# A change to a kernel

A Trainium2 kernel in raw Bass. Each change is traced through the code before it is run; then its result is given, and at the end why.

## The inputs

The reference program's inputs, by name, type and shape:

~~~text
x: float32 [16, 56, 512]
ctx_4096: float32 [16, 1500, 512]
L0_attn_norm_w: float32 [512]
L0_attn_in_proj_w: float32 [18560, 512]
L0_attn_conv_w: float32 [10240, 4]
L0_attn_conv_b: float32 [10240]
L0_attn_dt_bias: float32 [128]
L0_attn_A_log: float32 [128]
L0_attn_Dp: float32 [128]
L0_attn_gnorm_w: float32 [8192]
L0_attn_out_proj_w: float32 [512, 8192]
L0_ffn_W_base: float32 [512, 512]
L0_ffn_b_base: float32 [512]
L0_ffn_W_router: float32 [8, 512]
L0_ffn_lora_A: float32 [8, 16, 512]
L0_ffn_lora_B: float32 [8, 512, 16]
~~~

## The kernel

This version passes the check below. Parts that the changes do not touch are left out, as marked.

~~~python
import concourse.bass as bass
from concourse import mybir
from contextlib import ExitStack
f32 = mybir.dt.float32
f32r = mybir.dt.float32r
ALU = mybir.AluOpType
ACT = mybir.ActivationFunctionType
AX = mybir.AxisListType
P = 128
SEQS, LEN, DM = 16, 56, 512
TOK = SEQS * LEN
PAD = 64
PAIRS = SEQS // 2
HALF = TOK // 2
KT = DM // P
TT = TOK // P
# ... lines 17 to 38 left out
def layer_kernel(nc, A):
    ctx = ExitStack()
    with ctx:
        def sb(name, shape, dt=f32, stack=ctx):
            return stack.enter_context(nc.sbuf_tensor(name, shape, dt))
        def pb(name, shape):
            return ctx.enter_context(nc.psum_tensor(name, shape, f32))
        def sem(name):
            return ctx.enter_context(nc.semaphore(name))
        acc = sb("acc", [P, TT, DM])
        ident = sb("ident", [P, P])
# ... lines 50 to 83 left out
        causal_hi = sb("causal_hi", [P, LEN], f32, mix)
        wo_hi = sb("wo_hi", [P, 4, DM], f32r, mix)
        wo_lo = sb("wo_lo", [P, 4, DM], f32r, mix)
        y_hi = sb("y_hi", [P, 4, TOK], f32r, mix)
        y_lo = sb("y_lo", [P, 4, TOK], f32r, mix)
        part = sb("part", [P, TT, DM], f32, mix)
        gnorm = sb("gnorm", [P, GROUPS * CT], f32, mix)
        norm_w = sb("norm_w", [P, KT], f32, mix)
# ... lines 92 to 103 left out
        ssq = sb("ssq", [P, TT], f32, mix)
        spare = part[:].rearrange("p t d -> p (t d)")
        cs_all, dt_all = spare[:, 0:SEQS * PAD], spare[:, SEQS * PAD:2 * SEQS * PAD]
        mix.close()
# ... lines 108 to 125 stand in the diff
            nmax=1, esum=1, rsum=1, mv2=2, var2=1, rstd2=1, mv3=2, var3=1, rstd3=1,
            lg=8, nlm=1, le=8, lsum=1, lr=1, pr=8, v1=1, k1=8, km1=1, oh1=8, p2=8, v2=1, k2=8, km2=1,
            sel=8, top=8, tsum=1, tr=1, wgt=8, st2=6, st3=6)
        smalls = sb("smalls", [P, sum(widths.values())], f32, att)
        S, at = {}, 0
        for n, k in widths.items():
            S[n], at = smalls[:, at:at + k], at + k
        att.close()
        bank = pb("bank", [P, 8, 512])
# ... lines 135 to 138 left out
        turn = bank[:, 4, :]
        pv = bank[:, 5, :]
        ffn = bank[:, 6, :]
        misc = bank[:, 7, :]
        cs_dram = nc.dram_tensor("cs_scratch", (2, HEADS, PAIRS, LEN), f32).ap()
        names = """params_loaded dtw_loaded consts_set pool_step sqs_done ms0_set r0_set h_scaled
            hT_done h_evac_hi h_evac_lo dtw_hi dtw_lo dt_proj dt_act dt_dve cs_stored cst_done cst_evac
# ... lines 146 to 152 stand in the diff
            hw_done hw_tr hw_evac ffn_done ffn_read var3_done rstd3_done out_ready dstep""".split()
        s = {n: sem(n) for n in names}
        w_loaded = [sem(f"w_loaded{i}") for i in range(3)]
        wo_loaded = [sem(f"wo_loaded{i}") for i in range(2)]
# ... lines 157 to 163 stand in the diff
                if per * g + k > 0:
                    eng.wait_ge(semaphore, per * g + k)
            else:
                eng.wait_ge(semaphore, g * per + k)
# ... lines 168 to 175 left out
        def bank_seqs(t):
            return t.rearrange("p h (b i) -> p (h b) i", i=PAD)[:, :, 0:LEN]
        def every_other(ap, b):
            return ap.rearrange("p (q b) i -> p b q i", b=2)[:, b]
        def real(ap):
            return ap.rearrange("p (b i) -> p b i", b=SEQS)[:, :, 0:LEN]
# ... lines 182 to 186 left out
        LAST = GROUPS - 1
        last_bank = (0, 1, 2, 3, 6, 7, 5)
        def wait_unit(eng, unit):
            eng.wait_ge(unit_loaded[slot_of(unit)], 32 * (unit // RING + 1) + 16 * (unit // KR == PAIRS - 1))
# ... lines 191 to 197 stand in the diff
        block = ctx.enter_context(nc.Block())
        def over_groups(eng, body):
            for g in range(GROUPS):
                body(g)
        @block.sync
        def _(sp):
            x = A["x"].rearrange("(t p) d -> p t d", p=P)
            for i, (lo, hi) in enumerate(((0, 2), (2, 4), (4, TT))):
                sp.dma_start(part[:, lo:hi, :], x[:, lo:hi, :]).then_inc(x_loaded[i], 16)
            sp.dma_start(wo_raw[:, 0, :], A["w_dt"]).then_inc(s["dtw_loaded"], 16)
            for dst, src in ((norm_w[:], A["norm_w"]), (dt_bias[:], A["dt_bias"]), (a_log[:], A["a_log"]),
                             (conv_w[:], A["conv_w"].rearrange("p (t k) -> p t k", k=TAPS)),
                             (conv_b[:], A["conv_b"]), (gnorm[:], A["gnorm"]),
                             (skip[0:HD, :], A["skip"][0:1, :].broadcast_to([HD, GROUPS * CT])),
                             (skip[HD:P, :], A["skip"][1:2, :].broadcast_to([HD, GROUPS * CT]))):
                sp.dma_start(dst, src).then_inc(s["params_loaded"], 16)
            def load_w(g, idx):
                if not w_exists(g, idx):
                    return
                wait(sp, s["w_low"], WT, g, idx - 2)
                sp.dma_start(w_raw[:, idx % 3, :], A["w_in"][g * WT + idx, :, :]
                             ).then_inc(w_loaded[idx % 3], 16)
            def load_wo(g, c):
                if not within(g, c):
                    return
                wait(sp, s["wo_low"], CT, g, c - 1)
                if isinstance(g, int) and g == 0 and c == 0:
                    sp.wait_ge(s["dtw_lo"], 1)
                sp.dma_start(wo_raw[:, c % 2, :], A["w_out"][g * CT + c, :, :]).then_inc(wo_loaded[c % 2], 16)
            def load_cs(g, c):
                if not within(g, c):
                    return
                wait(sp, s["m_done"], CT, g, c - 3)
                for half in range(2):
                    src = cs_dram[half, bass.ds(g * 16 + 2 * c, 2), :, :].rearrange("h p i -> (h p i)")
                    sp.dma_start(decay[PAD * half:PAD * half + LEN, c % 4, :],
                                 src.unsqueeze(0).broadcast_to([LEN, TOK])).then_inc(cs_loaded[c % 4], 16)
            for idx in range(2):
                load_w(0, idx)
            sp.dma_start(acc[:], x).then_inc(s["residual_loaded"], 16)
            for idx in range(2, 8):
                load_w(0, idx)
            sp.wait_ge(s["cs_all_set"], 1)
# ... lines 241 to 244 left out
            sp.wait_ge(s["cs_stored"], 32)
            sp.wait_ge(s["zeroed"], 1)
            for c in range(3):
                load_cs(0, c)
            def group(g):
                for st in range(CT):
# ... lines 251 to 257 left out
                    if g == LAST and st == CT - 1:
                        sp.wait_ge(s["cb_done"], GROUPS)
                        sp.wait_ge(s["d_done"], GROUPS * CT)
                        sp.wait_ge(s["m_done"], GROUPS * CT - 2)
                        load_unit(0)
                    load_wo(g, st)
            rows = A["context"].rearrange("s p n -> (s p) n")
            def load_unit(unit):
                r, slot = unit % KR, slot_of(unit)
                for q in range(2):
                    first = (2 * (unit // KR) + q) * KP
                    spans = ((0, P),) if first + P <= SEQS * KP else ((0, 112), (112, KP))
                    for lo, hi in spans:
                        sp.dma_start(piece(unit)[lo:hi, q, :],
                                     rows[first + lo:first + hi, r * UNIT:(r + 1) * UNIT]
                                     ).then_inc(unit_loaded[slot], 16)
            over_groups(sp, group)
            sp.wait_ge(s["silu_done"], GROUPS * 10)
            sp.wait_ge(s["m_done"], GROUPS * CT)
            load_unit(1)
            sp.wait_ge(s["yres_done"], GROUPS * CT)
            load_unit(2)
            sp.wait_ge(s["outb_done"], GROUPS * TT)
            for unit in range(KR, RING):
# ... lines 282 to 288 stand in the diff
                sp.dma_start(dst, src).then_inc(s["ffn_loaded"], 16)
            for u in range(PAIRS):
                if 1 <= u < PAIRS - 1:
                    for r in range(KR):
# ... lines 293 to 299 stand in the diff
            g_ = nc.gpsimd
            g_.memset(ones[:], 1.0)
            g_.memset(epsc[:], -0.5)
            g_.memset(ident[:], 0.0).then_inc(s["pool_step"], 1)
            g_.memset(causal[:], 1.0)
            g_.memset(causal_hi[:], 1.0).then_inc(s["pool_step"], 1)
            pool.wait_ge(s["pool_step"], 2)
            g_.affine_select(out=ident[:], in_=ident[:], compare_op=ALU.not_equal, fill=1.0, base=0,
                             pattern=[[-1, P]], channel_multiplier=1)
            for mask, base in ((causal, 0), (causal_hi, PAD)):
                last = g_.affine_select(out=mask[:], in_=mask[:], compare_op=ALU.is_ge, fill=0.0, base=base,
                                        pattern=[[1, LEN]], channel_multiplier=-1)
            last.then_inc(s["consts_set"], 1)
            g_.memset(spread[:], 0.0).then_inc(s["pool_step"], 1)
            pool.wait_ge(s["consts_set"], 1)
            pool.wait_ge(s["pool_step"], 3)
            for q in range(2):
                last = g_.tensor_copy(spread[:, PAD * q:PAD * q + LEN], ident[:, LEN * q:LEN * (q + 1)])
            last.then_inc(s["spread_set"], 1)
            g_.memset(decay[:].rearrange("p a n -> p (a n)"), 0.0)
            g_.memset(bmat[:], 0.0)
            for e in range(EXP):
                g_.memset(order[:, e:e + 1], float(EXP - e))
            g_.memset(cmat[:], 0.0).then_inc(s["zeroed"], 1)
            for i, (lo, hi) in enumerate(((0, 4), (4, TT))):
                pool.wait_ge(s["ms0_set"], i + 1)
                g_.tensor_tensor(r0[:, lo:hi], ms0[:, lo:hi], epsc[:, lo:hi], ALU.pow).then_inc(s["r0_set"], 1)
            def split_low(g, idx):
# ... lines 328 to 332 left out
                g_.tensor_tensor(w_lo[:, slot, :], w_raw[:, slot, :], w_hi[:, slot, :].bitcast(f32),
                                 ALU.subtract).then_inc(s["w_low"], 1)
            pool.wait_ge(s["h_scaled"], TT)
            pool.wait_ge(s["dtw_hi"], 1)
            g_.tensor_tensor(wo_lo[:, 0, :], wo_raw[:, 0, :], wo_hi[:, 0, :].bitcast(f32),
                             ALU.subtract).then_inc(s["dtw_lo"], 1)
# ... lines 339 to 341 left out
            g_.tensor_tensor(acc[:], acc[:], acc[:], ALU.add).then_inc(s["residual_set"], 1)
            def y_low(g, c):
# ... lines 344 to 346 left out
                g_.tensor_tensor(y_lo[:, c % 4, :], yg[:, c % 2, :], y_hi[:, c % 4, :].bitcast(f32),
                                 ALU.subtract).then_inc(s["y_low"], 1)
            def add_squares(g, c):
# ... lines 350 to 352 left out
                g_.tensor_tensor(out=sqsum[:], in0=sq[:], in1=sqsum[:], op=ALU.add).then_inc(s["sqsum_done"], 1)
            def group_rms(g):
                wait(pool, s["ms_done"], 1, g, 0)
                g_.tensor_tensor(rg[:], ms[:], epsc[:], ALU.pow).then_inc(s["rg_done"], 1)
# ... lines 357 to 371 left out
            def ln1_scale(t):
                pool.wait_ge(s["ln1_var"], 2 * t + 2)
                g_.tensor_tensor(rstd1[:, t:t + 1], var1[:, t:t + 1], epsc[:, 0:1], ALU.pow).then_inc(s["ln1_pool"], 1)
                pool.wait_ge(s["ln1_pool"], t + 1)
                g_.tensor_tensor(shift1[:, t:t + 1], nmean1[:, t:t + 1], rstd1[:, t:t + 1],
                                 ALU.mult).then_inc(s["ln1_rstd"], 1)
            ln1_scale(0)
            pool.wait_ge(s["p_done"], GROUPS * CT)
            pool.wait_ge(s["m_done"], GROUPS * CT)
# ... lines 381 to 388 stand in the diff
                    at, end = lo + LEN * q, lo + LEN * (q + 1)
# ... lines 390 to 403 stand in the diff
            load_x1(1)
            def rstd2(u):
                pool.wait_ge(s["var2_done"], u + 1)
                g_.tensor_tensor(S["rstd2"], S["var2"], epsc[:, 0:1], ALU.pow).then_inc(s["rstd2_done"], 1)
            def rstd3(u):
# ... lines 409 to 431 stand in the diff
            pool.wait_ge(s["last_stored"], 32)
        @block.scalar
        def _(act):
            a = nc.scalar.activation
            for t in range(TT):
# ... lines 437 to 439 left out
                a(sq[:, 0:DM], part[:, t, :], ACT.Square, accum_out=ssq0[:, t:t + 1]).then_inc(s["sqs_done"], 1)
            act.wait_ge(s["params_loaded"], 16 * 8)
            act.wait_ge(s["dtw_loaded"], 16)
            a(wo_hi[:, 0, :], wo_raw[:, 0, :], ACT.Copy).then_inc(s["dtw_hi"], 1)
            def split_high(g, idx):
# ... lines 445 to 448 left out
                a(w_hi[:, idx % 3, :], w_raw[:, idx % 3, :], ACT.Copy).then_inc(s["w_high"], 1)
            split_high(0, 0)
            split_high(0, 1)
            for r, n in ((0, 4), (1, 3)):
                for k in range(KT):
                    i = 2 * k + r
                    act.wait_ge(s["hT_done"], KT * r + k + 1)
                    a(h_hi[:, k, r * 512:r * 512 + n * P], [proj[0], proj[1], yt, ob][i // 2][:, i % 2, 0:n * P],
                      ACT.Copy, scale=norm_w[:, k:k + 1]).then_inc(s["h_evac_hi"], 1)
            act.wait_ge(s["dt_proj"], 1)
            a(seqs(yg[:, 0, :]), bank_seqs(proj[1]), ACT.Identity,
              bias=dt_bias[:, 0:1]).then_inc(s["dt_act"], 1)
# ... lines 461 to 466 left out
            a(yg[:, 1, :], yg[:, 1, :], ACT.Ln, bias=1.0).then_inc(s["dt_act"], 1)
            def dt_token_major(i):
                act.wait_ge(s["cst_done"], i + 1)
                dst = (cs_j if i < 2 else dt_j)[:, 4 * (i % 2):4 * (i % 2) + 4, :]
                a(dst, bank[:, (4, 5, 7, 6)[i], :].rearrange("p (q h) -> p q h", q=4),
                  ACT.Copy).then_inc(s["cst_evac"], 1)
# ... lines 473 to 477 left out
            def silu(g, m, dst):
# ... lines 479 to 481 left out
                a(real(dst), seqs(conv[:, m % 2, :]), ACT.Silu).then_inc(s["silu_done"], 1)
# ... lines 483 to 491 left out
            def y_high(g, c):
# ... lines 493 to 496 left out
                a(y_hi[:, c % 4, :], yg[:, c % 2, :], ACT.Copy).then_inc(s["y_high"], 1)
# ... lines 498 to 506 left out
            def wo_high(g, c):
# ... lines 508 to 511 left out
                a(wo_hi[:, c % 4, :], wo_raw[:, c % 2, :], ACT.Copy,
                  scale=gnorm[:, bass.ds(g * CT + c, 1)]).then_inc(s["wo_high"], 1)
# ... lines 514 to 522 left out
            def group(g, steps=CT):
                live = has_group(g)
                first = isinstance(g, int) and g == 0
                for st in range(steps):
# ... lines 527 to 539 left out
                    if live:
# ... lines 541 to 555 left out
                        if first and st == 0:
                            act.wait_ge(s["dt_dve"], 5)
                            a(real(cs_all), seqs(sq[:]), ACT.Copy).then_inc(s["cs_all_set"], 1)
# ... lines 559 to 578 left out
                        if st == 5:
                            if first:
                                act.wait_ge(s["cs_stored"], 32)
                            for t in range(TT):
                                wait(act, s["outa_done"], TT, g, t + 1)
                                wait(act, s["sum_done"], TT, g, 0)
                                a(part[:, t, :], ob[:, t % 2, :], ACT.Copy).then_inc(s["outa_evac"], 1)
# ... lines 586 to 596 left out
            def queries(u):
                act.wait_ge(s["q_tr"], u + 1)
                act.wait_ge(s["s_mm"], 2 * u)
                src = turn.rearrange("p (k t) -> p k t", k=KT)
                for c in range(4):
                    for row in range(4):
                        last = a(qT[SQ * row:SQ * (row + 1), :, c, :], src[SQ * c:SQ * (c + 1)], ACT.Copy)
                last.then_inc(s["q_set"], 1)
            def first_queries():
                act.wait_ge(s["q_tr"], 1)
# ... lines 607 to 609 left out
                src = turn.rearrange("p (k t) -> p k t", k=KT)
                for half in range(2):
                    ks = slice(2 * half, 2 * half + 2)
                    for c in range(4):
                        for row in range(4):
                            last = a(qT[SQ * row:SQ * (row + 1), ks, c, :], src[SQ * c:SQ * (c + 1), ks], ACT.Copy)
                        if half == 0 or c < 3:
                            last.then_inc(s["q0_part"], 1)
                last.then_inc(s["q_set"], 1)
            def router_exp(u):
                act.wait_ge(s["lg_done"], u + 1)
# ... lines 621 to 627 stand in the diff
                at_least(act, s["z2_done"], u)
                a(probs[:].rearrange("p j (a i) -> p a j i", i=SQ), scores.rearrange("p a (j i) -> p a j i", i=SQ),
                  ACT.Exp, bias=S["nmax"], accum_out=S["esum"]).then_inc(s["exps_done"], 1)
            def probs_evac(u, r):
                act.wait_ge(s["pT_tr"], KR * u + r + 1)
                at_least(act, s["v_mm"], KR * (u - 1) + r + 1)
                a(probsT[:, KB * r:KB * (r + 1), :], bank[:, r, :].rearrange("p (j t) -> p j t", j=KB),
                  ACT.Copy).then_inc(s["pT_evac12"], 1)
# ... lines 636 to 638 left out
            for u in range(PAIRS):
                if u >= 1:
                    x2_evac(u - 1)
                probs_exp(u)
                if u >= 1:
                    router_exp(u - 1)
                probs_evac(u, 1)
                probs_evac(u, 2)
                if u + 1 < PAIRS:
# ... lines 648 to 657 stand in the diff
            v = nc.vector
            v.memset(hid[:].rearrange("p a n -> p (a n)"), 0.0)
            keep = sqsum[:]
            v.memset(keep, 1.0).then_inc(s["dt_dve"], 1)
            dve.wait_ge(s["dt_dve"], 1)
            v.memset(keep.rearrange("p (b i) -> p b i", i=LEN)[:, :, 0:1], 0.0)
            dve.wait_ge(s["zeroed"], 1)
            v.tensor_reduce(own[:], ident[:].rearrange("p (i a) -> p a i", a=SUB), AX.X, ALU.add)
            v.tensor_copy(causal[PAD:P, :], causal_hi[PAD:P, :]).then_inc(s["dstep"], 1)
            dve.wait_ge(s["dstep"], 1)
            for i, (lo, hi) in enumerate(((0, 4), (4, TT))):
                dve.wait_ge(s["sqs_done"], hi)
                v.tensor_scalar(ms0[:, lo:hi], ssq0[:, lo:hi], 1.0 / DM, RMS_EPS, ALU.mult,
                                ALU.add).then_inc(s["ms0_set"], 1)
# ... lines 672 to 675 left out
            for r, n in ((0, 4), (1, 3)):
                for k in range(KT):
                    i = 2 * k + r
                    dve.wait_ge(s["h_evac_hi"], KT * r + k + 1)
                    v.scalar_tensor_tensor(out=h_lo[:, k, r * 512:r * 512 + n * P],
# ... lines 681 to 683 left out
                                           op0=ALU.mult, op1=ALU.subtract).then_inc(s["h_evac_lo"], 1)
            dve.wait_ge(s["hT_done"], 8)
            v.memset(spare[:, 0:2 * SEQS * PAD], 0.0).then_inc(s["dt_dve"], 1)
            dve.wait_ge(s["dt_act"], 5)
            dve.wait_ge(s["dt_dve"], 2)
            v.scalar_tensor_tensor(out=real(dt_all), in0=seqs(yg[:, 0, :]), scalar=0.0,
                                   in1=seqs(yg[:, 1, :]), op0=ALU.max, op1=ALU.add).then_inc(s["dt_dve"], 1)
# ... lines 691 to 693 left out
            def running_sum():
                dve.wait_ge(s["dt_dve"], 4)
                v.tensor_tensor_scan(sq[:], keep, yg[:, 0, :], 0.0, ALU.mult, ALU.add).then_inc(s["dt_dve"], 1)
            def taps(g, idx, col, m):
                dst, src = seqs(conv[:, m % 2, :]), bank_seqs(proj[idx % 2])
                for sh in range(1, TAPS):
# ... lines 700 to 703 left out
                    v.scalar_tensor_tensor(out=dst[:, :, sh:LEN], in0=src[:, :, 0:LEN - sh],
                                           scalar=conv_w[:, bass.ds(col, 1), TAPS - 1 - sh],
                                           in1=dst[:, :, sh:LEN], op0=ALU.mult,
                                           op1=ALU.add).then_inc(s["conv_tap"], 1)
# ... lines 708 to 727 left out
            def wo_low(g, c):
                if not within(g, c):
                    return
                wait(dve, s["wo_high"], CT, g, c + 1)
                v.scalar_tensor_tensor(out=wo_lo[:, c % 4, :], in0=wo_raw[:, c % 2, :],
                                       scalar=gnorm[:, bass.ds(g * CT + c, 1)],
                                       in1=wo_hi[:, c % 4, :].bitcast(f32), op0=ALU.mult,
                                       op1=ALU.subtract).then_inc(s["wo_low"], 1)
# ... lines 736 to 747 left out
            def differences(g, c):
# ... lines 749 to 752 left out
                v.tensor_tensor(t, t, bc(cs_j[:, :, bass.ds(g * 16 + 2 * c, 2)].rearrange("p q h -> p h q"), 3, LEN),
                                ALU.subtract).then_inc(s["d_done"], 1)
# ... lines 755 to 768 left out
            def group_squares(g):
# ... lines 770 to 774 left out
                v.tensor_reduce(ssq[:], picked[:], AX.X, ALU.add).then_inc(s["ss_summed"], 1)
                wait(dve, s["ss_summed"], 1, g, 0)
                v.tensor_scalar(ms[:], ssq[:], 1.0 / (CT * P), RMS_EPS, ALU.mult, ALU.add).then_inc(s["ms_done"], 1)
            def add_output(g, t):
# ... lines 779 to 784 left out
                v.tensor_tensor(part[:, t, :], ob[:, (t + 1) % 2, :], part[:, t, :],
                                ALU.add).then_inc(s["psum_added"], 1)
                wait(dve, s["psum_added"], TT, g, t - TT + 1)
                v.scalar_tensor_tensor(out=acc[:, t, :], in0=part[:, t, :], scalar=rg[:, t:t + 1],
                                       in1=acc[:, t, :], op0=ALU.mult, op1=ALU.add).then_inc(s["sum_done"], 1)
            def last_halves(t):
# ... lines 791 to 793 left out
                v.tensor_tensor(part[:, t, :], bank[:, last_bank[t], :], part[:, t, :],
                                ALU.add).then_inc(s["psum_added"], 1)
            def last_sum(t):
                dve.wait_ge(s["psum_added"], LAST * TT + t + 1)
                dve.wait_ge(s["rg_done"], GROUPS)
                v.scalar_tensor_tensor(out=acc[:, t, :], in0=part[:, t, :], scalar=rg[:, t:t + 1],
                                       in1=acc[:, t, :], op0=ALU.mult, op1=ALU.add).then_inc(s["sum_done"], 1)
# ... lines 801 to 811 left out
            def norm1_stats(t):
                dve.wait_ge(s["sum_done"], (GROUPS - 1) * TT + t + 1)
                v.bn_stats(stats[:], acc[:, t, :]).then_inc(s["ln1_step"], 1)
# ... lines 815 to 817 left out
                v.tensor_scalar(var1[:, t:t + 1], mv1[:, t, 1:2], LN_EPS, None, ALU.add).then_inc(s["ln1_var"], 1)
# ... lines 819 to 865 left out
            v.tensor_tensor(y_lo[:, 3, :], yg[:, 1, :], y_hi[:, 3, :].bitcast(f32),
                            ALU.subtract).then_inc(s["y_low_last"], 1)
# ... lines 868 to 887 left out
            def link(ins):
                ins.then_inc(s["dstep"], 1)
                steps[0] += 1
                dve.wait_ge(s["dstep"], steps[0])
            def score_max(u):
                dve.wait_ge(s["s_mm"], 2 * (u + 1))
                at_least(dve, s["exps_done"], u)
                v.tensor_reduce(S["nmax"], scores, AX.XY, ALU.max, negate=True).then_inc(s["nmax_done"], 1)
            def probs_evac(u):
                dve.wait_ge(s["pT_tr"], KR * u + 1)
                at_least(dve, s["v_mm"], KR * (u - 1) + 1)
                v.tensor_copy(probsT[:, 0:KB, :], bank[:, 0, :].rearrange("p (j t) -> p j t", j=KB)
                              ).then_inc(s["pT_evac0"], 1)
            def norm2_sum(u):
# ... lines 902 to 909 stand in the diff
                link(v.bn_stats(S["st2"], x2[:, u % 2, :]))
                link(v.bn_aggr(S["mv2"], S["st2"]))
                v.tensor_scalar(S["var2"], S["mv2"][:, 1:2], LN_EPS, None, ALU.add).then_inc(s["var2_done"], 1)
            def norm2_apply(u):
# ... lines 914 to 919 stand in the diff
                v.tensor_reduce(S["nlm"], S["lg"], AX.X, ALU.max, negate=True).then_inc(s["lg_done"], 1)
            def route(u):
                dve.wait_ge(s["le_done"], u + 1)
                link(v.reciprocal(S["lr"], S["lsum"]))
                link(v.tensor_scalar(S["pr"], S["le"], S["lr"], None, ALU.mult))
                link(v.tensor_reduce(S["v1"], S["pr"], AX.X, ALU.max))
                link(v.scalar_tensor_tensor(out=S["k1"], in0=S["pr"], scalar=S["v1"], in1=order[:],
                                            op0=ALU.is_equal, op1=ALU.mult))
                link(v.tensor_reduce(S["km1"], S["k1"], AX.X, ALU.max))
                link(v.tensor_scalar(S["oh1"], order[:], S["km1"], None, ALU.is_equal))
                link(v.scalar_tensor_tensor(out=S["p2"], in0=S["oh1"], scalar=-4.0, in1=S["pr"], op0=ALU.mult,
                                            op1=ALU.add))
                link(v.tensor_reduce(S["v2"], S["p2"], AX.X, ALU.max))
                link(v.scalar_tensor_tensor(out=S["k2"], in0=S["p2"], scalar=S["v2"], in1=order[:],
                                            op0=ALU.is_equal, op1=ALU.mult))
                link(v.tensor_reduce(S["km2"], S["k2"], AX.X, ALU.max))
                link(v.scalar_tensor_tensor(out=S["sel"], in0=order[:], scalar=S["km2"], in1=S["oh1"],
                                            op0=ALU.is_equal, op1=ALU.add))
                link(v.tensor_tensor(S["top"], S["sel"], S["pr"], ALU.mult))
                link(v.tensor_reduce(S["tsum"], S["top"], AX.X, ALU.add))
                link(v.reciprocal(S["tr"], S["tsum"]))
                link(v.tensor_scalar(S["wgt"], S["top"], S["tr"], LORA_SCALE, ALU.mult, ALU.mult))
                v.tensor_tensor(hw.rearrange("p (e r) -> p e r", r=RANK),
                                misc[:, 0:P].rearrange("p (e r) -> p e r", r=RANK), bc(S["wgt"], 2, RANK),
                                ALU.mult).then_inc(s["hw_done"], 1)
            def hw_evac(u):
                dve.wait_ge(s["hw_tr"], u + 1)
                v.tensor_copy(hwT, misc[:, 0:P]).then_inc(s["hw_evac"], 1)
# ... lines 948 to 962 stand in the diff
                if u >= 1:
                    norm2_stats(u - 1)
                if 2 <= u < PAIRS:
                    norm3_sum(u - 2)
# ... lines 967 to 969 left out
                    norm3_sum(u - 2)
                if u >= 2:
                    norm3_stats(u - 2)
                    norm3_apply(u - 2)
# ... lines 974 to 979 stand in the diff
                    route_logits(u - 1)
                if following:
                    keys_part(u + 1, 2 if u >= 1 else 0, 0)
                if u < PAIRS:
# ... lines 984 to 1008 left out
        def _(pe):
            mm, tr = nc.tensor.matmul, nc.tensor.transpose
# ... lines 1011 to 1020 left out
            def product(out, hi, lo, as_scaled=False):
                for k in range(KT):
                    if as_scaled:
                        pe.wait_ge(s["h_evac_lo"], max(KT + k + 1, KT + 2))
# ... lines 1025 to 1033 left out
            def dt_token_major(i):
                pe.wait_ge(s["cs_all_set"], 1)
# ... lines 1036 to 1075 left out
            def out_product(t, b, g, done):
                for c in range(4):
                    if t == 0 and c in (0, 3):
                        wait(pe, s["y_low"], CT, g, done - (c == 0))
                        wait(pe, s["wo_low"], CT, g, done - (c == 0))
# ... lines 1081 to 1093 left out
            def sum_last_squares():
                pe.wait_ge(s["yres_done"], GROUPS * CT)
                pe.wait_ge(s["sqsum_done"], 7 * LAST + CT - 3)
                for n, squares in enumerate((sqsum, sq, sq_last)):
                    if n:
                        pe.wait_ge(s["sq_done"], LAST * CT + CT - 2 + n)
                    for i in range(P // SUB):
                        last = mm(bank[SUB * i:SUB * (i + 1), 4, 0:TT * SUB].rearrange("p (t a) -> p t a", a=SUB),
# ... lines 1102 to 1104 left out
            def last_part(t, c):
                tok = slice(t * P, (t + 1) * P)
                for i, (y, w) in enumerate(((y_hi, wo_hi), (y_hi, wo_lo), (y_lo, wo_hi))):
                    last = mm(bank[:, last_bank[t], :], y[:, c % 4, tok], w[:, c % 4, :], start=(c == 4 and i == 0),
                              stop=(c == 7 and i == 2))
                return last
            def last_ready(c):
                wait(pe, s["wo_low"], CT, LAST, c + 1)
                if c == CT - 1:
                    pe.wait_ge(s["y_low_last"], 1)
# ... lines 1115 to 1124 stand in the diff
                pe.wait_ge(s["ss_picked"], GROUPS)
                pe.wait_ge(s["spread_set"], 1)
                for k in range(KT):
                    last = mm(turn[:, k * P:(k + 1) * P], acc[:, 0, k * P:(k + 1) * P], spread[:],
                              start=True, stop=True)
                last.then_inc(s["q_tr"], 1)
# ... lines 1131 to 1221 left out
            def score_first():
# ... lines 1223 to 1225 left out
                for c in range(4):
                    pe.wait_ge(s["q0_part"], c + 1)
# ... lines 1228 to 1231 left out
                for c in range(4):
                    if c < 3:
                        pe.wait_ge(s["q0_part"], 5 + c)
# ... lines 1235 to 1239 left out
            def turn_x2(u):
                pe.wait_ge(s["x2_done"], u + 1)
                if u == 0:
                    pe.wait_ge(s["psum_added"], GROUPS * TT)
                at_least(pe, s["hw_evac"], u)
                for k in range(KT):
                    last = tr(misc[:, k * P:(k + 1) * P], x2[:, u % 2, k * P:(k + 1) * P], ident[:])
                last.then_inc(s["x2_tr"], 1)
# ... lines 1248 to 1258 left out
                        turn_x2(u - 1)
                    last = score_block(b)
                    if b % 8 == 7:
                        last.then_inc(s["s_mm"], 1)
# ... lines 1263 to 1275 stand in the diff
            def lora(u):
                pe.wait_ge(s["hw_evac"], u + 1)
                mm(ffn, hwT, wlb[:], start=False, stop=True).then_inc(s["ffn_done"], 1)
            def turn_probs(u, r):
                if r == 0:
                    pe.wait_ge(s["exps_done"], u + 1)
                for j in range(KB):
                    last = tr(bank[:, r, j * P:(j + 1) * P], probs[:, KB * r + j, :], ident[:])
                last.then_inc(s["pT_tr"], 1)
            def values(u, r):
                wait_unit(pe, KR * u + r)
                if r == 0:
                    at_least(pe, s["z2_done"], u)
# ... lines 1289 to 1293 left out
                for j in range(KB):
                    for q in range(2):
                        last = mm(pv[PAD * q:PAD * (q + 1), :], probsT[0:KP, KB * r + j, PAD * q:PAD * (q + 1)],
                                  piece(KR * u + r)[0:KP, q, j * DM:(j + 1) * DM],
# ... lines 1298 to 1321 left out
def layouts(inputs):
# ... lines 1323 to 1337 left out
    w_base = flat("L0_ffn_W_base").reshape(DM, KT, P).transpose(2, 1, 0).reshape(P, KT * DM)
# ... lines 1339 to 1373 left out
~~~

## The check

Each version is built for the chip and then run in the instruction-level simulator with its race detector on. The run must end, and the outputs must be finite and agree with the reference within bounds. A version can fail by a data race, a semaphore race, a deadlock, NaN or inf, wrong values, a read of memory that it has not written, or a refusal by the build. The simulator fills memory that was never written with NaN and refuses most reads of bytes that still belong to an earlier tile.

## Change 1, to the kernel above

~~~diff
--- before.py
+++ after.py
@@ -108,18 +108,23 @@
         att = ExitStack()
         keysT = sb("keysT", [P, 2, NB, KJ, SQ], f32, att)
         ring_a = sb("ring_a", [P, KR, 2, UNIT], f32, att)
-        x1p = sb("x1p", [P, 3, DM], f32, att)
+        x1p = sb("x1p", [P, 2, DM], f32, att)
         qT = sb("qT", [P, KT, 4, P], f32, att)
         ring_b = sb("ring_b", [P, RING - KR, 2, UNIT], f32, att)
         probs = sb("probs", [P, KJ, P], f32, att)
         probsT = probs
         x2 = sb("x2", [P, 2, DM], f32, att)
         x2T = sb("x2T", [P, KT, P], f32, att)
-        wbT = sb("wbT", [P, KT, DM], f32, att)
+        x2hi = sb("x2hi", [P, KT - 1, P], f32r, att)
+        x2lo = sb("x2lo", [P, KT - 1, P], f32r, att)
+        wb_hi = sb("wb_hi", [P, KT - 1, DM], f32r, att)
+        with ExitStack() as raw:
+            wb_raw = sb("wb_raw", [P, KT - 1, DM], f32, raw)
+        wb_lo = sb("wb_lo", [P, KT - 1, DM], f32r, att)
+        wb_end = sb("wb_end", [P, DM], f32, att)
         waT = sb("waT", [P, KT, P + EXP], f32, att)
         wlb = sb("wlb", [P, DM], f32, att)
         bias = sb("bias", [P, DM], f32, att)
-        z3 = sb("z3", [P, 2, DM], f32, att)
         hw = sb("hw", [P, P], f32, att)[:]
         hwT = sb("hwT", [P, P], f32, att)[:]
         widths = dict(
@@ -146,7 +151,7 @@
             w_high w_low w_used tap0_done conv_tap silu_done gate_done t_done hd_done y_done yres_done
             p_done y_high y_low sq_done sqsum_done d_done abs_done exp_done m_done cb_done cbm_done
             ss_done ss_picked ss_summed ms_done rg_done outa_done outa_evac outb_done psum_added sum_done
-            wo_high wo_low zeroed z3_set last_stored cs_all_set y_low_last q0_part spread_set
+            wo_high wo_low zeroed z3_set last_stored wb_high wb_low x2hi_set x2lo_set cs_all_set y_low_last q0_part spread_set
             residual_loaded residual_set ln1_step ln1_pool ln1_var ln1_rstd x1_set ffn_loaded x1p_zero
             q_tr q_set lowest_set kT_set s_mm v_mm nmax_done exps_done pT_tr pT_evac0 pT_evac12
             z2_done var2_done rstd2_done x2_done x2_tr x2_evac route_done lg_done le_done
@@ -157,7 +162,7 @@
         cs_loaded = [sem(f"cs_loaded{i}") for i in range(4)]
         unit_loaded = [sem(f"unit_loaded{i}") for i in range(RING)]
         x_loaded = [sem(f"x_loaded{i}") for i in range(3)]
-        x1_loaded = [sem(f"x1_loaded{i}") for i in range(3)]
+        x1_loaded = [sem(f"x1_loaded{i}") for i in range(2)]
         stored = [sem(f"stored{i}") for i in range(2)]
         def wait(eng, semaphore, per, g, k):
             if isinstance(g, int):
@@ -191,7 +196,7 @@
         def x1_pieces(u):
             return sum(1 + ((2 * u + q) * LEN // P != ((2 * u + q + 1) * LEN - 1) // P) for q in range(2))
         def x1_landed(u):
-            return 16 * sum(x1_pieces(k) for k in range(u % 3, u + 1, 3))
+            return 16 * sum(x1_pieces(k) for k in range(u % 2, u + 1, 2))
         def at_least(eng, semaphore, value):
             if value > 0:
                 eng.wait_ge(semaphore, value)
@@ -282,7 +287,8 @@
                 load_unit(unit)
             sp.wait_ge(s["sum_done"], GROUPS * TT)
             sp.wait_ge(s["q_tr"], 1)
-            for dst, src in ((wbT[:], A["w_base"].rearrange("p (k n) -> p k n", k=KT)),
+            for dst, src in ((wb_raw[:], A["w_base"].rearrange("p (k n) -> p k n", k=KT)[:, 0:KT - 1]),
+                             (wb_end[:], A["w_base"].rearrange("p (k n) -> p k n", k=KT)[:, KT - 1]),
                              (waT[:], A["w_a"].rearrange("p (k n) -> p k n", k=KT)),
                              (wlb[:], A["w_b"]),
                              (bias[:], A["b_base"].broadcast_to([P, DM]))):
@@ -293,7 +299,7 @@
                         sp.wait_ge(s["v_mm"], KR * (u - 1) + r + 1)
                         load_unit(KR * (u + 1) + r)
             sp.wait_ge(s["out_ready"], PAIRS)
-            sp.dma_start(A["out"][(2 * PAIRS - 2) * LEN:(2 * PAIRS - 1) * LEN, :], z3[0:LEN, (PAIRS - 1) % 2, :]
+            sp.dma_start(A["out"][(2 * PAIRS - 2) * LEN:(2 * PAIRS - 1) * LEN, :], x2[0:LEN, (PAIRS - 1) % 2, :]
                          ).then_inc(s["last_stored"], 16)
         @block.gpsimd
         def _(pool):
@@ -381,8 +387,8 @@
             pool.wait_ge(s["hd_done"], 2 * GROUPS * CT)
             g_.memset(x1p[:].rearrange("p a d -> p (a d)"), 0.0).then_inc(s["x1p_zero"], 1)
             def load_x1(u):
-                at_least(pool, s["z2_done"], u - 2)
-                at_least(pool, s["q_tr"], u - 2)
+                at_least(pool, s["z2_done"], u - 1)
+                at_least(pool, s["q_tr"], u - 1)
                 lo, hi = 2 * LEN * u, 2 * LEN * (u + 1)
                 pool.wait_ge(s["x1_set"], (hi - 1) // P + 1)
                 for q in range(2):
@@ -390,14 +396,14 @@
                     row = PAD * q
                     while at < end:
                         n = min(end, (at // P + 1) * P) - at
-                        g_.dma_start(x1p[row:row + n, u % 3, :], acc[at % P:at % P + n, at // P, :]
-                                     ).then_inc(x1_loaded[u % 3], 16)
+                        g_.dma_start(x1p[row:row + n, u % 2, :], acc[at % P:at % P + n, at // P, :]
+                                     ).then_inc(x1_loaded[u % 2], 16)
                         at, row = at + n, row + n
             def store(u):
                 pool.wait_ge(s["out_ready"], u + 1)
                 for q in range(2):
                     g_.dma_start(A["out"][(2 * u + q) * LEN:(2 * u + q + 1) * LEN, :],
-                                 z3[PAD * q:PAD * q + LEN, u % 2, :]).then_inc(stored[u % 2], 16)
+                                 x2[PAD * q:PAD * q + LEN, u % 2, :]).then_inc(stored[u % 2], 16)
             pool.wait_ge(s["x1p_zero"], 1)
             load_x1(0)
             ln1_scale(1)
@@ -409,23 +415,28 @@
                 pool.wait_ge(s["var3_done"], u + 1)
                 g_.tensor_tensor(S["rstd3"], S["var3"], epsc[:, 0:1], ALU.pow).then_inc(s["rstd3_done"], 1)
             def add_bias(u):
-                pool.wait_ge(s["x2_done"], u + 1)
-                at_least(pool, stored[u % 2], 32 * (u // 2))
+                pool.wait_ge(s["x2_tr"], u + 1)
                 if u == 0:
-                    pool.wait_ge(s["ffn_loaded"], 64)
-                g_.tensor_tensor(z3[:, u % 2, :], x2[:, u % 2, :], bias[:], ALU.add).then_inc(s["z3_set"], 1)
+                    pool.wait_ge(s["ffn_loaded"], 80)
+                g_.tensor_tensor(x2[:, u % 2, :], x2[:, u % 2, :], bias[:], ALU.add).then_inc(s["z3_set"], 1)
+            def base_low():
+                pool.wait_ge(s["wb_high"], 1)
+                g_.tensor_tensor(wb_lo[:], wb_raw[:], wb_hi[:].bitcast(f32),
+                                 ALU.subtract).then_inc(s["wb_low"], 1)
             for u in range(PAIRS + 1):
                 if u >= 1:
                     rstd2(u - 1)
+                if 1 <= u < PAIRS - 1:
+                    load_x1(u + 1)
                 if u >= 2:
                     rstd3(u - 2)
                     store(u - 2)
+                if u == 1:
+                    base_low()
                 if u >= 1:
                     add_bias(u - 1)
                 if u + 2 < TT:
                     ln1_scale(u + 2)
-                if u < PAIRS - 2:
-                    load_x1(u + 2)
             rstd3(PAIRS - 1)
             for i in range(2):
                 pool.wait_ge(stored[i], 32 * (PAIRS // 2 - i))
@@ -621,7 +632,11 @@
                 a(S["le"], S["lg"], ACT.Exp, bias=S["nlm"], accum_out=S["lsum"]).then_inc(s["le_done"], 1)
             def x2_evac(u):
                 act.wait_ge(s["x2_tr"], u + 1)
-                a(x2T[:], misc.rearrange("p (k t) -> p k t", k=KT), ACT.Copy).then_inc(s["x2_evac"], 1)
+                at_least(act, s["ffn_done"], u)
+                src = misc.rearrange("p (k t) -> p k t", k=KT)
+                a(x2T[:], src, ACT.Copy).then_inc(s["x2_evac"], 1)
+                act.wait_ge(s["x2_evac"], u + 1)
+                a(x2hi[:], x2T[:, 0:KT - 1, :], ACT.Copy).then_inc(s["x2hi_set"], 1)
             def probs_exp(u):
                 act.wait_ge(s["nmax_done"], u + 1)
                 at_least(act, s["pT_tr"], KR * u)
@@ -648,10 +663,13 @@
                     queries(u + 1)
                 if u + 2 < TT:
                     first_norm(u + 2)
+                if u == 0:
+                    act.wait_ge(s["ffn_loaded"], 80)
+                    a(wb_hi[:], wb_raw[:], ACT.Copy).then_inc(s["wb_high"], 1)
             x2_evac(PAIRS - 1)
             router_exp(PAIRS - 1)
             act.wait_ge(s["out_ready"], PAIRS)
-            act.dma_start(A["out"][(2 * PAIRS - 1) * LEN:2 * PAIRS * LEN, :], z3[PAD:PAD + LEN, (PAIRS - 1) % 2, :]
+            act.dma_start(A["out"][(2 * PAIRS - 1) * LEN:2 * PAIRS * LEN, :], x2[PAD:PAD + LEN, (PAIRS - 1) % 2, :]
                           ).then_inc(s["last_stored"], 16)
         @block.vector
         def _(dve):
@@ -902,8 +920,9 @@
                 dve.wait_ge(s["exps_done"], u + 1)
                 link(v.reciprocal(S["rsum"], S["esum"]))
                 dve.wait_ge(s["v_mm"], KR * (u + 1))
-                dve.wait_ge(x1_loaded[u % 3], x1_landed(u))
-                v.scalar_tensor_tensor(out=x2[:, u % 2, :], in0=pv, scalar=S["rsum"], in1=x1p[:, u % 3, :],
+                at_least(dve, stored[u % 2], 32 * (u // 2))
+                dve.wait_ge(x1_loaded[u % 2], x1_landed(u))
+                v.scalar_tensor_tensor(out=x2[:, u % 2, :], in0=pv, scalar=S["rsum"], in1=x1p[:, u % 2, :],
                                        op0=ALU.mult, op1=ALU.add).then_inc(s["z2_done"], 1)
             def norm2_stats(u):
                 dve.wait_ge(s["z2_done"], u + 1)
@@ -914,6 +933,12 @@
                 dve.wait_ge(s["rstd2_done"], u + 1)
                 v.tensor_scalar(x2[:, u % 2, :], x2[:, u % 2, :], S["mv2"][:, 0:1], S["rstd2"], ALU.subtract,
                                 ALU.mult).then_inc(s["x2_done"], 1)
+            def x2_low(u):
+                dve.wait_ge(s["x2_evac"], u + 1)
+                dve.wait_ge(s["x2hi_set"], u + 1)
+                at_least(dve, s["ffn_done"], u)
+                v.tensor_tensor(x2lo[:], x2T[:, 0:KT - 1, :], x2hi[:].bitcast(f32),
+                                ALU.subtract).then_inc(s["x2lo_set"], 1)
             def route_logits(u):
                 dve.wait_ge(s["route_done"], u + 1)
                 link(v.tensor_copy(S["lg"], misc[:, P:P + EXP]))
@@ -948,15 +973,15 @@
             def norm3_sum(u):
                 dve.wait_ge(s["ffn_done"], u + 1)
                 dve.wait_ge(s["z3_set"], u + 1)
-                v.tensor_tensor(z3[:, u % 2, :], ffn, z3[:, u % 2, :], ALU.add).then_inc(s["ffn_read"], 1)
+                v.tensor_tensor(x2[:, u % 2, :], ffn, x2[:, u % 2, :], ALU.add).then_inc(s["ffn_read"], 1)
             def norm3_stats(u):
                 dve.wait_ge(s["ffn_read"], u + 1)
-                link(v.bn_stats(S["st3"], z3[:, u % 2, :]))
+                link(v.bn_stats(S["st3"], x2[:, u % 2, :]))
                 link(v.bn_aggr(S["mv3"], S["st3"]))
                 v.tensor_scalar(S["var3"], S["mv3"][:, 1:2], LN_EPS, None, ALU.add).then_inc(s["var3_done"], 1)
             def norm3_apply(u):
                 dve.wait_ge(s["rstd3_done"], u + 1)
-                v.tensor_scalar(z3[:, u % 2, :], z3[:, u % 2, :], S["mv3"][:, 0:1], S["rstd3"], ALU.subtract,
+                v.tensor_scalar(x2[:, u % 2, :], x2[:, u % 2, :], S["mv3"][:, 0:1], S["rstd3"], ALU.subtract,
                                 ALU.mult).then_inc(s["out_ready"], 1)
             for u in range(PAIRS + 1):
                 following = 1 <= u + 1 < PAIRS
@@ -974,6 +999,8 @@
                 if following and u >= 1:
                     keys_part(u + 1, 0, 0)
                     keys_part(u + 1, 1, 0)
+                if u >= 1:
+                    x2_low(u - 1)
                 if u < PAIRS:
                     score_max(u)
                 if u >= 1:
@@ -1115,10 +1142,10 @@
                 else:
                     wait(pe, s["y_low"], CT, LAST, c + 1)
             def turn_queries(u):
-                pe.wait_ge(x1_loaded[u % 3], x1_landed(u))
+                pe.wait_ge(x1_loaded[u % 2], x1_landed(u))
                 pe.wait_ge(s["q_set"], u)
                 for k in range(KT):
-                    last = tr(turn[:, k * P:(k + 1) * P], x1p[:, u % 3, k * P:(k + 1) * P], ident[:])
+                    last = tr(turn[:, k * P:(k + 1) * P], x1p[:, u % 2, k * P:(k + 1) * P], ident[:])
                 last.then_inc(s["q_tr"], 1)
             def turn_first_queries():
                 pe.wait_ge(s["x1_set"], 1)
@@ -1263,13 +1290,22 @@
             def feed_forward(u):
                 pe.wait_ge(s["x2_evac"], u + 1)
                 if u == 0:
-                    pe.wait_ge(s["ffn_loaded"], 64)
+                    pe.wait_ge(s["ffn_loaded"], 80)
                 for k in range(KT):
                     last = mm(misc[:, 0:P + EXP], x2T[:, k, :], waT[:, k, :], start=(k == 0), stop=(k == KT - 1))
                 last.then_inc(s["route_done"], 1)
                 at_least(pe, s["ffn_read"], u)
-                for k in range(KT):
-                    mm(ffn, x2T[:, k, :], wbT[:, k, :], start=(k == 0), stop=False)
+                mm(ffn, x2T[:, KT - 1, :], wb_end[:], start=True, stop=False)
+                pe.wait_ge(s["x2hi_set"], u + 1)
+                for k in range(KT - 1):
+                    mm(ffn, x2hi[:, k, :], wb_hi[:, k, :], start=False, stop=False)
+                if u == 0:
+                    pe.wait_ge(s["wb_low"], 1)
+                for k in range(KT - 1):
+                    mm(ffn, x2hi[:, k, :], wb_lo[:, k, :], start=False, stop=False)
+                pe.wait_ge(s["x2lo_set"], u + 1)
+                for k in range(KT - 1):
+                    mm(ffn, x2lo[:, k, :], wb_hi[:, k, :], start=False, stop=False)
             def turn_hw(u):
                 pe.wait_ge(s["hw_done"], u + 1)
                 tr(misc[:, 0:P], hw, ident[:]).then_inc(s["hw_tr"], 1)
~~~

### Trace

1. The hunks, in order.
- Allocation: `x1p` goes from three slots to two. `wbT` becomes `wb_hi`, `wb_lo`, `wb_end`, with `wb_raw` on a nested stack. `x2hi` and `x2lo` are new, and `z3` goes.
- Names: `wb_high wb_low x2hi_set x2lo_set` appear; `x1_loaded` has two semaphores and `x1_landed` counts modulo 2.
- SP: five weight loads instead of four; the final store reads `x2`.
- Pool: `load_x1` uses `u % 2` and thresholds `u - 1`, and moves to after `rstd2`. `store` and `add_bias` use `x2`; `base_low` is new.
- ACT: `x2_evac` gains two waits and a second copy; `wb_hi` is written at the end of trip 0; the final store changes.
- DVE: `norm2_sum` waits on `stored`; `x2_low` is new; norm3 works in `x2`.
- PE: `turn_queries` uses modulo 2; `feed_forward` accumulates one fp32 product and nine f32r products in bank 6.

2. Space and aliasing. Old bytes per partition: `x1p` 6144, `wbT` 8192, `z3` 4096, together 18432. New: 4096 + 1536 + 1536 + 6144 + 6144 + 2048 = 21504. Growth is 3072 bytes. Several dimensions are in omitted lines, so the total cannot be formed. `wb_raw` and `wb_lo` are both 6144 bytes, allocated one after the other once `raw` closes, so a stack allocator gives them one address.

3. Is that overlay ordered? The DMA writes `wb_raw`. ACT runs `act.wait_ge(s["ffn_loaded"], 80)`, copies into `wb_hi` and increments `wb_high`. Pool waits `wb_high` >= 1, then subtracts from `wb_raw` into `wb_lo`. The input and output elements coincide one for one, and each Q7 core handles the same partitions on both sides. PE reads `wb_lo` only after `wb_low` >= 1. Five DMAs at 16 make 80, and all three waits say 80. The names closed under `raw` are not read after `wb_low`.

4. Does PE see `wb_hi` before its first product? PE waits `x2hi_set` >= 1. That increment belongs to ACT trip 1, after the `wb_hi` copy of trip 0 in ACT's strict FIFO. The Trainium skill's page "TensorE: Matmul & The Clock Gate" gives ACT a strict FIFO, so the later copy's completion follows the earlier one.

5. The `x1p` slots. `load_x1(0)` and `load_x1(1)` run before the loop with no threshold. In the loop `1 <= u < 7` loads pairs 2 to 7, so all eight load. `load_x1(2)` overwrites slot 0: `z2_done` >= 1 covers `norm2_sum(0)`, and `q_tr` >= 1 the first queries, which read `acc`. `load_x1(3)` needs 2 and 2: `turn_queries(1)` and `norm2_sum(1)`. `load_x1(7)` needs 6 and 6, which release pair 5. The count on `x1_loaded[u % 2]` cannot be met by a later pair, because that pair is issued only after both waiters of the earlier pair passed.

6. Is the moved load able to block? `load_x1(2)` at Pool trip 1 needs `x1_set` >= 335 // 128 + 1 = 3; `ln1_scale(2)` ran at trip 0. Pair 3 needs 4 with scale 3 from trip 1; pair 4 needs 5; pair 6 needs 7 with scale 6 from trip 4, loaded at trip 5. The load for pair u + 1 now follows `rstd2(u - 1)`, which needs `norm2_stats(u - 1)` and so `values(u - 1)`. A cycle would need PE to issue `turn_queries(u + 1)` before `values(u - 1)`. The PE loop is left out; the printed `turn_x2(u - 1)` inside the scores of u already requires those values, and no printed line puts the queries ahead of them.

7. `x2` taking over the role of `z3`. `norm2_apply(u)` writes, then PE transposes with increment `x2_tr`. `add_bias(u)` waits `x2_tr` >= u + 1, so PE's read is over before Pool overwrites. `norm3_sum` waits `z3_set`, adds bank 6 in place, and stats and apply follow. The store waits `out_ready`. Reuse: `norm2_sum(2)` waits `stored[0]` >= 32, which is `store(0)` with two DMAs; `norm2_sum(3)` waits `stored[1]` >= 32; `norm2_sum(7)` waits 96, stores 1, 3 and 5. Per "DMA: Bandwidth & Descriptors" in the Trainium skill, only the full multiple of 16 shows that a transfer has landed, and these thresholds are full counts.

8. Does that wait deadlock? DVE trip u issues `norm3_apply(u - 2)` before `norm2_sum(u)`. Pool trip u issues `rstd3(u - 2)` and `store(u - 2)` before `add_bias(u - 1)`. For u = 2, `rstd3(0)` needs `var3_done` 1, which needs `z3_set` 1 from Pool trip 1, already issued. For u = 7 the same order holds with pair 5. The final pair 7 is stored by SP and ACT from slot 1 after `out_ready` 8; Pool's own final thresholds, 128 and 96, match stores 0 to 6.

9. `x2T`, `x2hi`, `x2lo`. ACT writes `x2T`, waits its own `x2_evac` >= u + 1, then writes `x2hi`. DVE waits both and writes `x2lo`. On the next pair, ACT waits `ffn_done` >= u before overwriting. `lora(u - 1)` follows `pe.wait_ge(s["x2lo_set"], u)` in PE order, so DVE's reads of `x2T` and `x2hi` are also behind it. DVE's own `ffn_done` wait protects `x2lo`.

10. Could the new `ffn_done` wait close a cycle? For trips 2 to 7, DVE runs `norm3_sum(u - 2)`, which waits `ffn_done` >= u - 1, before score work of that trip; ACT's `x2_evac(u - 1)` wants the same value. `lora(u - 2)` needs `router_exp(u - 2)`, issued by ACT one trip earlier. At trip 8, `x2_evac(7)` wants 7, and `router_exp(6)` was issued in trip 7.

11. Could `x2_low` close one? It stands before `score_max(u)` and needs only `turn_x2(u - 1)` and ACT's first item of the trip. ACT's `probs_exp(u)`, waiting for `nmax_done`, stands after `x2_evac(u - 1)`. In front of it on DVE stand the key parts for u + 1; their waits are left out. For pair 0, PE also wants `wb_low`: Pool reaches `base_low` after `rstd2(0)` and `load_x1(2)`, neither needing `feed_forward(0)`.

12. Operands and arithmetic. f32r tiles are written by ACT copy, DVE subtract and Pool subtract; Pool touches no PSUM. Shapes are 128 by 128 and 128 by 512, one bank. Only `x2T[:, KT - 1]` times `wb_end` carries `start=True`; the rest add across the full bank and `lora` stops the group. Indices 0 to 2 receive hi·hi, hi·lo and lo·hi, index 3 the full fp32 product. The missing lo·lo term is tiny. Nothing is counted twice.

13. Shifted overlays on the old `mix` area. `qT` and `ring_b` sit 2048 bytes lower, `waT` 7168 higher. Weight loads wait for `sum_done` complete and `q_tr`; `ring_b` waits for `outb_done` complete. The exact neighbours are in omitted lines, so this part stays open without evidence of a conflict.

14. Weighing. No printed line yields a fault. The open risks are the 3072 extra bytes, the shifted overlays and the unseen PE order. The riskiest new access is Pool's in-place write into `x2`, closed by `pool.wait_ge(s["x2_tr"], u + 1)`. The forecast is a pass, with a build refusal for space or an overlay race as the remaining ways to fail.

Verdict before the run: it passes the check (chance of passing: 80 in 100).

### Result

The version passed the check. It also gave the right result on a Trainium2 chip.

## Why change 1 passed

A near version failed with a data race:

~~~text
PsumBankConflict: PSUM bank conflict (core 0): PE WRITE(bank) and the earlier Activation READ(bank) both use PSUM bank 7, partitions 0-31, and nothing orders them: the earlier instruction is Activation instruction #827 and engine PE is only synchronized with Activation instructions through #826.
Prior Instruction I-3764 : ACT Activation out=[dt.float32r@x2hi_set:[[384, 128], [1, 384]]] in=[dt.float32@bank_set+3584:[[4096, 128], [1, 384]], 0, 1, 0] func=ActivationFunctionType.Copy  update:S[x2hi_set]++1
[cut]
~~~

From that version to this one:

~~~diff
--- before.py
+++ after.py
@@ -636,5 +636,6 @@
                 src = misc.rearrange("p (k t) -> p k t", k=KT)
                 a(x2T[:], src, ACT.Copy).then_inc(s["x2_evac"], 1)
-                a(x2hi[:], src[:, 0:KT - 1], ACT.Copy).then_inc(s["x2hi_set"], 1)
+                act.wait_ge(s["x2_evac"], u + 1)
+                a(x2hi[:], x2T[:, 0:KT - 1, :], ACT.Copy).then_inc(s["x2hi_set"], 1)
             def probs_exp(u):
                 act.wait_ge(s["nmax_done"], u + 1)
~~~

The new rounding copy could most easily have broken bank 7. Before its router product overwrites `misc[:, 0:P + EXP]`, `feed_forward(u)` waits for `pe.wait_ge(s["x2_evac"], u + 1)` and, for pair 0, for the weight loads, which say nothing of ACT's reads; its wait on `x2hi_set` stands after that product. So `x2_evac` must cover every ACT read of the transposed values in `misc`. It does here: `a(x2T[:], src, ACT.Copy)` is the only such read, and `a(x2hi[:], x2T[:, 0:KT - 1, :], ACT.Copy)` reads SBUF, after ACT waits for its own `x2_evac`.

The near version took `x2hi` from `src[:, 0:KT - 1]`, a second read of bank 7 after the increment. Its message names that copy, `dt.float32r@x2hi_set` with input at `bank_set+3584` (7 × 512), as Activation #827, with PE ordered only through #826, likely the `x2T` copy. The part of the message shown does not name the PE instruction; likely it is the first router product. Partitions 0-31 are where it is reported.

The rule is in the message and in the Trainium skill's "PSUM — Partial Sum Buffer": two engines may not be in one bank and quadrant at once. The page says the hardware raises `PSUM_COLLISION` and does not stall. The near version on a chip: not run.

The trace in hindsight. The forecast was right. Step 9 came nearest: it follows ACT's wait on its own `x2_evac` and the reuse of `x2T`, `x2hi` and `x2lo`, but never asks which memory the `x2hi` copy reads or what releases bank 7 to PE. Step 14 instead ranks the in-place write into `x2` as riskiest.
Step 11 is false in "needs only `turn_x2(u - 1)` and ACT's first item": `x2_low(u - 1)` also has its own wait, `ffn_done` >= u - 1. In DVE trips 2 to 7 `norm3_sum(u - 2)` has already met that value.
Steps 2, 6, 11 and 13 rest partly on left-out lines. The passing run settles the space, overlay and deadlock doubts for the simulator; on the chip only a right result is known.

To carry over. When an evacuation of a PSUM bank gains a second consumer, check that the semaphore releasing the bank to TensorE covers the last read of it, or that the new consumer reads the SBUF copy after waiting for it.
